# A change to a kernel

A Trainium2 kernel in Tile. Each change is traced through the code before it is run; then its result is given, and at the end why.

## The inputs

From the reference program:

~~~python
kernel_name = 'mk_pixart_seq_d1_seqx_r4_5fe24f'
~~~

The reference program's inputs, by name, type and shape:

~~~text
x: float32 [16, 256, 256]
cond_1024: float32 [16, 256]
ctx_1024: float32 [16, 256, 256]
L0_xcond_W_mod: float32 [256, 1536]
L0_xcond_b_mod: float32 [1536]
L0_xcond_W_qkv: float32 [256, 768]
L0_xcond_b_qkv: float32 [768]
L0_xcond_W_proj: float32 [256, 256]
L0_xcond_b_proj: float32 [256]
L0_xcond_W_qc: float32 [256, 256]
L0_xcond_b_qc: float32 [256]
L0_xcond_W_kvc: float32 [256, 512]
L0_xcond_b_kvc: float32 [512]
L0_xcond_W_cproj: float32 [256, 256]
L0_xcond_b_cproj: float32 [256]
L0_xcond_W_mlp1: float32 [256, 1024]
L0_xcond_b_mlp1: float32 [1024]
L0_xcond_W_mlp2: float32 [1024, 256]
L0_xcond_b_mlp2: float32 [256]
~~~

## The kernel

This version passes the check below. Parts that the changes do not touch are left out, as marked.

~~~python
from collections import defaultdict
from itertools import islice, zip_longest
from contextlib import ExitStack
import concourse.bass as bass
import concourse.tile as tile
from concourse import mybir
from concourse.masks import make_identity
from concourse._compat import with_exitstack
F32 = mybir.dt.float32
F32R = mybir.dt.float32r
AF = mybir.ActivationFunctionType
ALU = mybir.AluOpType
AX = mybir.AxisListType
P = 128
# ... lines 15 to 23 left out
):
    nc = tc.nc
    B, N, H = x.shape
    NH = 16
    HD = H // NH
    SCALE = HD ** -0.5
    NT = N // P
    KC = H // P
    MLP = W_mlp1.shape[1]
    NF = MLP // P
    class InOrder:
        def __init__(self, eng, on):
            self.eng, self.on = eng, on
        def __getattr__(self, op):
            f = getattr(self.eng, op)
            def issue(*a, **k):
# ... lines 40 to 46 stand in the diff
    work = ctx.enter_context(tc.tile_pool(name="work", bufs=2))
    dram = ctx.enter_context(tc.tile_pool(name="dram", bufs=2, space=bass.MemoryType.DRAM))
    psum = ctx.enter_context(tc.tile_pool(name="psum", bufs=2, space=bass.MemoryType.PSUM))
    LONG, SHORT = "gen", "tr"
    ps_turn = [0]
    def ps_gen(name, tag=None):
        if tag is None and ps_turn[0] is not None:
            ps_turn[0] ^= 1
            tag = (SHORT, LONG)[ps_turn[0]]
        tag = tag or SHORT
        return psum.tile([P, 512], F32, tag=tag, name=name, bufs=2)
    wz = const.tile([P, P], F32, name="wz")
    DVE.memset(wz, 0.0)
    ident = const.tile([P, P], F32, name="ident")
# ... lines 61 to 64 left out
    vts = [const.tile([P, NT, NH, 32], F32, name=f"v{i}") for i in range(3)]
# ... lines 66 to 68 left out
    BMOD, BQKV, BQC, BKVC, BM1 = 0, 12, 18, 20, 24
# ... lines 70 to 72 left out
    X = {}
    def tok(ap, b):
        return ap[b].rearrange("(t p) h -> p t h", p=P)
    def load_x(b):
        X[b] = work.tile([P, NT, H], F32, tag="x", name=f"x_{b}", bufs=5)
        SP.dma_start(X[b], tok(x, b))
    brow = const.tile([32, P], F32, name="brow")
    def stage(w_ap, c0, name, tag="pt", bufs=5, t=None, q=SP):
        if t is None:
# ... lines 82 to 90 stand in the diff
    Wqc = wtile("wqc", H)
    Wkc, Wvc, Wcp = wtile("wkc", H), wtile("wvc", H), wtile("wcp", H)
    cpT = const.tile([P, 12, B], F32, name="cpT")
# ... lines 94 to 99 stand in the diff
    cd = dram.tile([1, H], F32, name="cd", bufs=1)
# ... lines 101 to 114 stand in the diff
                          bias.unsqueeze(2).to_broadcast([P, n, B]), ALU.add)
    def cols_wide(dst, w, lhs, bias, name):
        row = work.tile([B, H], F32, tag="xg", name=f"row_{name}")
        pst = ps_gen(f"ps_{name}")
        for k in range(KC):
            PE.matmul(pst[:B, :H], lhs[:, k], w[:, k], start=(k == 0), stop=(k == KC - 1))
        ACT.copy(row, pst[:B, :H])
        yield
        pst = ps_gen(f"psc_{name}")
        for n in range(KC):
            PE.transpose(pst[:, n * B:(n + 1) * B], row[:, n * P:(n + 1) * P], ident[:B, :B])
        DVE.tensor_tensor(dst, pst[:, :KC * B].rearrange("p (n b) -> p n b", b=B),
                          bias.unsqueeze(2).to_broadcast([P, KC, B]), ALU.add)
    def busy(n, where):
        for _ in range(n):
            PE.matmul(where[:, :P], wz, wz, start=True, stop=True)
    ts = [work.tile([P, 2, KC, H], F32, tag="pt", name=f"wf{i}", bufs=5) for i in range(3)]
    wm0, wm1, wk, wq, wv = (ts[i // 2][:, i % 2] for i in range(5))
    dummy = const.tile([P, 2], F32, name="dummy")
# ... lines 134 to 139 stand in the diff
        stage(W_mod, 0, "", t=wm0)
        stage(W_qkv, 0, "", t=wq)
        load_x(1)
        stage(W_qkv, 2 * H, "", t=wv)
    def f_silu():
        ACT.activation(dummy, mhalf, AF.Tanh)
        ACT.activation(th, c_sb, AF.Tanh, scale=0.5)
        DVE.scalar_tensor_tensor(th, th, 1.0, c_sb, ALU.add, ALU.mult)
    def f_turn():
        pst = st[:, 1, 480:]
# ... lines 150 to 152 left out
    def f_brow():
        pst = sp[:, 1, :32]
        PE.transpose(pst[:, :32], brow, ident[:32, :32])
        ACT.copy(bT, pst[:, :32])
    def f_scale():
        cols(cpT[:, 2:4], [wm1], sT, bT[:, BMOD + 2:BMOD + 4], "scale")
    def f_sc1():
        DVE.tensor_scalar(sc1[:, 0], cpT[:, 2:4], 1.0, None, ALU.add)
    def f_shift():
# ... lines 162 to 173 stand in the diff
        bc = const.tile([1, H], F32, name="bc")
        wg, wp = stage(W_mod, 2 * H, "wga", "g", 3), stage(W_proj, 0, "wp_f", "g", 3)
# ... lines 176 to 182 stand in the diff
            PE.matmul(pst[:B, :H], sT[:, k], wg[:, k], start=(k == 0), stop=(k == KC - 1))
        DVE.tensor_tensor(gA[:, 0], pst[:B, :H], bb[:, 0], ALU.add)
        yield
        pst = ps_gen("ps_pb")
        for k in range(KC):
            PE.matmul(pst[:B, :H], bqkv[:, 4 + k], wp[:, k], start=(k == 0), stop=(k == KC - 1))
        DVE.tensor_tensor(gA[:, 1], pst[:B, :H], bb[:, 1], ALU.add)
# ... lines 190 to 195 stand in the diff
                      start=(k == 0), stop=(k == KC - 1))
# ... lines 197 to 210 stand in the diff
        split(Wcp[0], Wcp[1], wcp)
    class Box:
        pass
    def layernorm(src, name):
        o = Box()
        def stats():
            o.st = work.tile([P, NT, 6], F32, tag="bnst", bufs=4, name=f"st_{name}")
            for t in range(NT):
                DVE.bn_stats(o.st[:, t], src()[:, t])
# ... lines 220 to 229 left out
        def apply(eng=E_['LN'].get(name[0])):
# ... lines 231 to 234 left out
            for t in range(NT):
                if eng == "act":
                    ACT.activation(o.xn[:, t], src()[:, t], AF.Identity, bias=nb[:, t:t + 1],
                                   scale=o.rs[:, t:t + 1])
                else:
                    (DVE if eng == "dve" else POOL).tensor_scalar(
                        o.xn[:, t], src()[:, t], o.mv[:, t, 0:1], o.rs[:, t:t + 1],
                        ALU.subtract, ALU.mult)
        o.steps, o.pow = [stats, rstd, apply], pow
        return o
    def transposed(src, name, scale=None, pool=False):
        o = Box()
        def turn():
            o.ps = ps_gen(f"psT_{name}", SHORT)
            for f in range(KC):
                for t in range(NT):
# ... lines 251 to 258 stand in the diff
            else:
                for f in range(KC):
                    ACT.activation(hi[:, f], o.ps[:, f * N:(f + 1) * N], AF.Identity, scale=scale[f])
        def low():
            hi, lo = o.xT
            if scale is None:
                DVE.tensor_tensor(lo.rearrange("p k n -> p (k n)"), o.ps,
                                  hi.rearrange("p k n -> p (k n)"), ALU.subtract)
            else:
# ... lines 268 to 282 stand in the diff
        return o
    def mm3(dst, W, f, xT):
        n = 0
        for k in range(KC):
            for a, b in ((W[0], xT[0]), (W[0], xT[1]), (W[1], xT[0])):
                PE.matmul(dst, a[:, k, f * P:(f + 1) * P], b[:, k],
                          start=(n == 0), stop=(n == 3 * KC - 1))
                n += 1
    def mm3_tok(dst, xT, t, W, kn=KC, start=True, stop=True):
# ... lines 292 to 297 left out
    def lane(o, half):
        rows = slice(half * 64, half * 64 + 64)
        for low in (False, True):
            for f in range(2):
                for k in range(KC):
                    for a, b in (((1, 0),) if low else ((0, 0), (0, 1))):
                        xT, W = o.src.xT, o.W
# ... lines 305 to 314 left out
    def lanes(x, y):
        if x:
            x.ps, x.fresh = ps_gen(f"ps_{x.name}", LONG), True
        return zip_longest(*(lane(o, half) for half, o in enumerate((x, y)) if o))
    def run(steps, n=12):
        for _ in islice(steps, n):
            pass
    def to_stack(W, src, bias, dst, which, name):
        o = Box()
        lo_row = (2, 1)[which]
        o.W, o.src, o.tok, o.name = W, src, False, name
        def first():
            o.ps = ps_gen(f"ps_{name}", LONG)
            mm3(o.ps[:, 0:N], W, 0, src.xT)
        def third():
            mm3(o.ps[:, N:], W, 1, src.xT)
        def second():
            third()
            high()
        def high():
            o.hi = work.tile([P, KC, N], F32R, tag="qkh", name=f"h_{name}", bufs=3)
            for f in range(KC):
                ACT.activation(o.hi[:, f], o.ps[:, f * N:(f + 1) * N], AF.Identity, bias=bias[f])
        def low():
            o.lo = work.tile([P, KC, N], F32R, tag="qkl", name=f"l_{name}", bufs=3)
            for f in range(KC):
                DVE.scalar_tensor_tensor(o.lo[:, f], o.ps[:, f * N:(f + 1) * N], bias[f], o.hi[:, f],
# ... lines 342 to 366 stand in the diff
        o.W, o.src, o.tok, o.name = W, src, True, f"v_{name}"
        def first():
            o.ps = ps_gen(f"psv_{name}", SHORT)
            mm3_tok(o.ps[:, 0:H], src.xT, 0, W)
        def second():
# ... lines 372 to 378 stand in the diff
    X1 = {}
    G = {}
    X2d = dram.tile([B, N, H], F32, name="x2d", bufs=1)
    def load(u):
        if u.kind == "s":
            load_x(u.b)
        else:
            u.ct = work.tile([P, NT, H], F32, tag="c", name=f"c_{u.b}")
            SP.dma_start(u.ct, tok(ctxt, u.b))
    def bc_t(ap):
        return ap.unsqueeze(1).to_broadcast([P, NT, H])
    def build_pre(u):
        b = u.b
        u.mx = None
        if u.kind == "s":
            ln = layernorm(lambda: X[b], f"s{b}")
            u.ln = [ln]
            T = transposed(lambda: ln.xn, f"s{b}", [sc1[:, 0, f, b:b + 1] for f in range(KC)])
            u.T = [T]
            u.K = to_stack(Wk, T, [bqkv[:, 2 + f, b:b + 1] for f in range(KC)], u.k, 1, f"k{b}")
            u.Q = to_stack(Wq, T, [bqkv[:, f, b:b + 1] for f in range(KC)], u.q, 0, f"q{b}")
            u.V = to_v(Wv, T, u.v, f"s{b}")
        else:
            lc = layernorm(lambda: u.ct, f"c{b}")
            lx = layernorm(lambda: X1[b], f"q{b}")
            u.ln = [lc, lx]
# ... lines 405 to 412 stand in the diff
        W = Wp if u.kind == "s" else Wcp
        o = Box()
        def begin():
            if u.kind == "c":
                return
            G[b] = work.tile([P, 2, H], F32, tag="g", name=f"g_{b}", bufs=3)
            SP.dma_start(G[b].rearrange("p a h -> p (a h)"),
                         gd[b, 0:2].rearrange("a h -> (a h)").partition_broadcast(P))
        def gate():
            if u.kind == "c":
# ... lines 423 to 447 stand in the diff
            o.t1 = t1
            ACT.copy(t1.rearrange("p t h -> p (t h)"), o.ps)
        def add():
# ... lines 451 to 457 stand in the diff
                o.out = t1
        def store():
# ... lines 460 to 468 stand in the diff
    def s_tile(u, g, par, t, bank=None, home=sp):
        alone = bank is None
        if alone:
            turn_of_s[0] ^= 1
            bank = turn_of_s[0]
        apart = isinstance(home, tuple)
        for j in range(2):
            PE.matmul((home[bank] if apart else home[:, bank])[:, j * N:(j + 1) * N],
                      u.q[par * 64:par * 64 + 63, 2 * g + j, t * P:(t + 1) * P],
# ... lines 478 to 484 left out
        if alone or apart:
            src = home[bank] if apart else sp[:, bank]
            DVE.tensor_reduce(mx[:, par, g // 2, a, t], src.rearrange("p (j n) -> p j n", j=2),
                              AX.X, ALU.max)
        elif bank == 1:
            DVE.tensor_reduce(mx[:, :, g // 2, a, t], home.rearrange("p r (j n) -> p r j n", j=2),
                              AX.X, ALU.max)
        yield
    def m_part(u, hf):
        pst = ps_gen(f"psm_{u.n}_{hf}", SHORT)
# ... lines 495 to 503 stand in the diff
                      u.k[par * 64:par * 64 + 64, pair, c * P:(c + 1) * P],
                      u.q[par * 64:par * 64 + 64, pair, :], start=True, stop=True)
            if c == 0:
                yield
        yield
    def exp(u, pair):
        u.pt[pair] = work.tile([P, 2, NT, N], F32, tag="pt", name=f"pt_{u.n}_{pair}", bufs=5)
        ACT.activation(u.pt[pair].rearrange("p r c n -> p (r c n)"), st.rearrange("p r n -> p (r n)"),
                       AF.Exp, scale=SCALE)
    later = []
    def exps():
        for f in later:
            f()
        later.clear()
    def in_turn(*pieces):
        for _ in range(2):
            for f in pieces:
                next(f)
    def av_part(u, g):
        if g % 2 == 0:
# ... lines 524 to 542 stand in the diff
        u = Box()
# ... lines 544 to 550 stand in the diff
    def mlp_load(b):
        m = M[b] = Box()
        m.h, m.hT = {}, {}
        m.xt = work.tile([P, NT, H], F32, tag="x", name=f"x2_{b}", bufs=5)
        SP.dma_start(m.xt, tok(X2d, b))
        m.ln = layernorm(lambda: m.xt, f"m{b}")
    def mlp_bias(b):
        POOL.tensor_tensor(M[b].xt, M[b].xt, bc_t(cb), ALU.add)
# ... lines 559 to 563 left out
    def mlp_residual(b):
        m = M[b]
        m.g = work.tile([P, 2, H], F32, tag="g", name=f"gm_{b}", bufs=3)
        SP.dma_start(m.g.rearrange("p a h -> p (a h)"),
                     gd[b, 2:4].rearrange("a h -> (a h)").partition_broadcast(P))
        m.xg = work.tile([P, NT, H], F32, tag="xg", name=f"xmg_{b}")
        DVE.tensor_tensor(m.xg, m.xt, bc_t(m.g[:, 1]), ALU.add)
    def mlp_T(b):
        m = M[b]
        pst = ps_gen(f"psT_m{b}", SHORT)
        for f in range(KC):
# ... lines 575 to 581 stand in the diff
                              cpT[:, 6 + f, b:b + 1], ALU.mult, ALU.add)
        if b in E_['DV']:
            DVE.tensor_copy(hi, y)
        else:
            for f in range(KC):
                ACT.activation(hi[:, f], pst[:, f * N:(f + 1) * N], AF.Identity,
                               bias=cpT[:, 6 + f, b:b + 1], scale=sc1[:, 1, f, b:b + 1])
        DVE.tensor_tensor(lo, y, hi, ALU.subtract)
        m.xT = (hi, lo)
    NCH = NF // 2
    def mlp_first(b, c, park=None):
# ... lines 593 to 601 left out
        M[b].h[c] = ph
    def mlp_gelu(b, c):
        ph = M[b].h.pop(c)
        hf = work.tile([P, 2, N], F32, tag="pt", name=f"hf_{b}_{c}", bufs=5)
        hh = work.tile([P, 2, N], F32R, tag="qkh", name=f"hh_{b}_{c}", bufs=3)
        hl = work.tile([P, 2, N], F32R, tag="qkl", name=f"hl_{b}_{c}", bufs=3)
        for dst in (hf, hh):
# ... lines 609 to 615 left out
        M[b].hT[c] = (hh, hl)
    def mlp_second(b, c):
        m = M[b]
        hT = m.hT.pop(c)
        if c == 0:
            m.po = [(sp, st)[b % 2][:, t, :H] for t in range(NT)]
        for t in range(NT):
            mm3_tok(m.po[t], hT, t, [W2[0][:, 2 * c:2 * c + 2], W2[1][:, 2 * c:2 * c + 2]],
                    kn=2, start=(c == 0), stop=(c == NCH - 1))
        if c == NCH - 1:
# ... lines 626 to 632 stand in the diff
    W1 = [wself[:, 8 * i:8 * i + 8].rearrange("p (k c) h -> p k (c h)", k=KC) for i in range(2)]
    W2 = [big[2][:, 0], big[2][:, 1]]
    def mlp_w1():
        wf = []
        SP.dma_start(cb, cd[0].partition_broadcast(P))
        for j in range(4):
            wf.append(stage(W_mlp1, j * H, f"w1_{j}", "x"))
            yield
# ... lines 641 to 668 left out
    def mlp_w2():
        wf = []
        for j in range(4):
            wf.append(work.tile([P, 2, H], F32, tag="x", name=f"w2_{j}", bufs=5))
# ... lines 673 to 682 left out
        pst = ps_gen("ps_gm")
# ... lines 684 to 691 left out
    at = defaultdict(list)
    w1, w2, rest = mlp_w1(), mlp_w2(), setup_rest()
    u0, u1 = units[:2]
    def one_rows(i):
        for par in range(2):
            SP.dma_start(big[i][par * 64 + 63:par * 64 + 64, 1].bitcast(F32), ones)
    u2 = units[2]
    word = {}
    for n, v in (("0", u0), ("1", u1), ("2", u2)):
# ... lines 701 to 707 left out
        word["L" + n + "e"] = lambda v=v: v.ln[0].steps[2]("act")
        word["T" + n + "a"] = lambda v=v: (v.T[0].turn(), v.T[0].high())
        word["T" + n + "b"] = v.T[0].low
    for n, v in (("0", u0), ("1", u1), ("2", u2)):
        word["T" + n + "t"], word["T" + n + "h"], word["T" + n + "l"] = v.T[0].parts
        word["T" + n + "p"] = v.T[0].low_pool
        for c in "KQ":
            o = getattr(v, c)
# ... lines 716 to 726 stand in the diff
        for h in range(2):
            word[f"m{n}.{h}"] = lambda n=n, h=h: m_part(units[n], h)
    for n in range(3):
        word[f"one{n}"] = lambda n=n: one_rows(n)
    for n in range(3):
        for h, c in enumerate("qk"):
            for e, q in (("", DVE), ("p", POOL)):
                word[f"z{n}{c}{e}"] = lambda n=n, h=h, q=q: q.memset(big[n][:, h].bitcast(F32), 0.0)
    for n in range(40):
        word[f"b{n}"] = lambda n=n: busy(n, sp[:, 0])
        word[f"d{n}"] = lambda n=n: busy(n, ps_gen("ps_warm", SHORT))
        word[f"c{n}"] = lambda n=n: busy(n, st[:, 1])
    for n in (2, 3, 4):
        word[f"ld{n}"] = lambda n=n: load(units[n])
    u3 = units[3]
    for k, f in zip("abpc", (u3.ln[0].steps[0], lambda: u3.ln[0].steps[1](False), u3.ln[0].pow, u3.ln[0].steps[2])):
# ... lines 743 to 749 stand in the diff
    for i in range(3):
        for n, f in (("b", f_b), ("hi", f_hi), ("lo", f_lo)):
            word[n + "qkv"[i]] = lambda f=f, i=i: f(i)
    for w in E_['PRE'].split():
        word[w]()
    for p, ws in E_['SL'].items():
        at[p] += [word[w] for w in ws.split()]
    ACT.on, POOL.on, SP.on = E_['ON']
    at_end = defaultdict(list)
    def end(p, f, *a):
        at_end[p // 16 - 1, p % 16].append(lambda: f(*a))
    for b, ps in enumerate(E_['M']):
# ... lines 762 to 768 stand in the diff
        v, e = unit(n + 1), k
        s = []
        if v:
            s = [s_tile(v, e // 2, par, e % 2, par, home) for par in range(2)]
        if n < 0:
            in_turn(*s)
            return
        t = [t_part(units[n], k, par) for par in range(2)]
        in_turn(*s)
        in_turn(*t)
        later.append(lambda: exp(units[n], k))
    def beat(n, k):
        if n < 0:
            visit(n, k, (st, sp)[k % 2])
            return
        cur, prev, nxt = unit(n), unit(n - 1), unit(n + 1)
# ... lines 785 to 881 stand in the diff
            elif ls:
                ls.ln[0].pow()
                ls.ln[0].steps[2]()
            if early:
                early.ln[1].steps[0]()
            v = unit(n + 5)
            if v and v.kind == "c":
                load(v)
        elif k == 6:
# ... lines 891 to 917 stand in the diff
        for k in range(8):
            beat(n, k)
            for f in at[n, k]:
                f()
            if (n - nu, k) in W1P:
                next(w1, None)
            if (n - nu, k) in W2P:
                next(w2, None)
            for q in (2 * k, 2 * k + 1):
# ... lines 927 to 937 stand in the diff
    mlp_gelu(*chunks[0])
    next(pst)()
    mlp_first(*chunks[5])
    next(pst)()
    for i, (b, c) in enumerate(chunks):
        ACT.on = i < E_['AP']
        if i + 1 < len(chunks):
            mlp_gelu(*chunks[i + 1])
# ... lines 946 to 951 left out
        for _, f in zip(range(1), pst):
# ... lines 953 to 980 left out
def kernel(**inputs):
# ... lines 982 to 988 left out
    for name, a in _layout(inputs).items():
        arrays[f"in_{name}_dram"] = a
        args.append(nc.dram_tensor(f"in_{name}_dram", a.shape, _mybir.dt.from_np(a.dtype), kind="ExternalInput").ap())
    for i, (shape, dtype) in enumerate(_OUTS):
        dt = _mybir.dt.from_np(_np.dtype(dtype))
        args.append(nc.dram_tensor(f"out_{i}_dram", shape, dt, kind="ExternalOutput").ap())
# ... lines 995 to 998 left out
~~~

## The check

Each version is built for the chip and then run in the instruction-level simulator with its race detector on. The run must end, and the outputs must be finite and agree with the reference within bounds. A version can fail by a data race, a semaphore race, a deadlock, NaN or inf, wrong values, a read of memory that it has not written, or a refusal by the build. The simulator fills memory that was never written with NaN and refuses most reads of bytes that still belong to an earlier tile. Tile gives a tile its slot at its first write; tiles of one tag take their slots in the order in which the code first writes them, while other ready work may be reordered; a deadlock over slots is found when the kernel is built. The race detector takes semaphore waits and drains, with what follows from them, as order. Queue order serves between TensorE's matmuls and transposes, except in the row-tile case below; on another engine it does not order a compute instruction's write after an earlier compute instruction's read, whatever the distance. It also counts as data races, when nothing orders them, two engines on one PSUM bank and 32-partition quadrant, reads included; two matmuls from different row tiles of one tiling mode into one bank and quadrant; and two Pool instructions in which different Q7 cores both read or both write the same 16 partitions, the cores being counted from each operand's start partition. A wait on an engine's compute instruction covers its earlier compute instructions. Most reads of SBUF or PSUM bytes last written under another tensor's name are refused, padding included.

## Change 1, to the kernel above

~~~diff
--- before.py
+++ after.py
@@ -40,7 +40,7 @@
                 i = f(*a, **k)
                 return tc.keep_in_program_order(i) if self.on else i
             return issue
-    E_ = {'M': ((-17, -12, -10, -1, 1), (0, 3, 4, 7, 9), (8, 11, 13, 15)), 'CUT': 8, 'LN': {'s': 'pool', 'c': 'pool', 'q': 'pool'}, 'ON': (1, 1, 1), 'L0': -16, 'L1': 1, 'S0': -7, 'A0': 0, 'T0': 1, 'H': (7, 11, 14, 15), 'S1': 5, 'A1': 7, 'L2': 9, 'T1': 9, 'S2': 32, 'AP': 23, 'DV': (0, 1), 'HP': (1, 0), 'BZ': {}, 'AV': {1: [(1, 2), (1, 3)], 9: [(0, 0), (0, 1)]}, 'AHEAD': (0, 0, 0, 0, 0, 2), 'W1P': [(-9, 1), (-8, 1), (-7, 1), (-6, 1), (-5, 1), (-5, 5), (-4, 1), (-4, 3), (-4, 5), (-3, 1), (-3, 3), (-3, 5), (-2, 1)], 'W2P': [(-4, 7), (-3, 0), (-3, 4), (-3, 6), (-3, 7), (-2, 2), (-2, 4), (-2, 6), (-1, 0), (-1, 1)], 'XP': 1, 'IL': 1, 'MF': 0, 'SH': 4, 'RAMP': 1, 'HA': 1, 'MP': 16, 'W': (7, 1, 0, 0), 'PRE': 'z0qp z0kp load rest ld2 one0 silu b12 brow L0a turn L0b b4 L0d scale T0t sc1 hik lok T0h T0l b4 shift b4 hiq L1a L1b bk loq K0a K0b K0x0 K0x1 K0y0p K0y1p L1d T1t K0l T1h K0l0 K0l1 Q0a Q0m bq Q0h Q0x0 Q0y0p Q0x1 Q0y1p T1l Q0l Q0l0 Q0l1 z1kp z1qp K1a K1b hiv lov Q1a Q1b K1x0 K1x1 K1y0 K1y1 K1l K1l0 K1l1 Q1x0 Q1x1 Q1y0 Q1y1 Q1l Q1l0 Q1l1 L2a L2b L2c V0a V0b bv b5 ld3', 'SL': {(-1, 0): 'V1a', (-1, 1): 'T2t T2h T2p vone z2kp z2qp', (-1, 2): 'V1b', (-1, 3): 'rest', (-1,4): 'M0 rest one1 ld4', (-1, 5): 'K2a L3a', (-1, 6): 'K2m L3b L3p L3c', (-1, 7): 'd3 one2 rest', (0, 0): 'd6 rest', (0, 1): 'rest', (0, 2): 'd3', (0, 4): 'rest', (1, 0): 'rest', (1, 2): 'rest', (1, 4): 'rest', (30, 0): 'd3', (30, 1): 'd2', (30, 2): 'd3', (30, 5): 'd3', (31, 1): 'd2'}}
+    E_ = {'M': ((-17, -12, -10, -1, 1), (0, 3, 4, 7, 9), (8, 11, 13, 15)), 'LN': {'s': 'pool', 'c': 'pool', 'q': 'pool'}, 'ON': (1, 1, 1), 'H': (7, 11, 14, 15), 'AP': 23, 'DV': (0, 1), 'HP': (1, 0), 'W1P': [(-9, 1), (-8, 1), (-7, 1), (-6, 1), (-5, 1), (-5, 5), (-4, 1), (-4, 3), (-4, 5), (-3, 1), (-3, 3), (-3, 5), (-2, 1)], 'W2P': [(-4, 7), (-3, 0), (-3, 4), (-3, 6), (-3, 7), (-2, 2), (-2, 4), (-2, 6), (-1, 0), (-1, 1)], 'PRE': 'z0qp z0kp load rest ld2 one0 silu b12 brow L0a turn L0b b4 L0d scale T0t sc1 hik lok T0h T0l b4 shift b4 hiq L1a L1b bk loq K0a K0b K0x K0yp L1d T1t K0l T1h K0s Q0a Q0m bq Q0h Q0x Q0yp T1l Q0l Q0s z1kp z1qp K1a K1b hiv lov Q1a Q1b K1x K1y K1l K1s Q1x Q1y Q1l Q1s L2a L2b L2c V0a V0b bv b5 ld3', 'SL': {(-1, 0): 'V1a', (-1, 1): 'T2t T2h T2p vone z2kp z2qp', (-1, 2): 'V1b', (-1, 3): 'rest', (-1,4): 'M0 rest one1 ld4', (-1, 5): 'K2a L3a', (-1, 6): 'K2m L3b L3p L3c', (-1, 7): 'd3 one2 rest', (0, 0): 'd6 rest', (0, 1): 'rest', (0, 2): 'd3', (0, 4): 'rest', (1, 0): 'rest', (1, 2): 'rest', (1, 4): 'rest', (30, 0): 'd3', (30, 1): 'd2', (30, 2): 'd3', (30, 5): 'd3', (31, 1): 'd2'}}
     PE = InOrder(nc.tensor, True)
     ACT, DVE, POOL, SP = (InOrder(e, True) for e in (nc.scalar, nc.vector, nc.gpsimd, nc.sync))
     const = ctx.enter_context(tc.tile_pool(name="const", bufs=1))
@@ -82,9 +82,17 @@
             t = work.tile([P, KC, H], F32, tag=tag, name=name, bufs=bufs)
         q.dma_start(t, w_ap[:, c0:c0 + H].rearrange("(k p) c -> p k c", p=P))
         return t
+    def apart(w):
+        return w.rearrange("p k (q c) -> p k c q", c=KC)
+    def chunks_of(w):
+        return w.rearrange("p k (c q) -> p k c q", c=KC)
     def split(hi, lo, src, eng=POOL, hp=0):
         (DVE, POOL, ACT)[E_['HP'][hp]].tensor_copy(hi, src) if E_['HP'][hp] < 2 else ACT.copy(hi, src)
         eng.tensor_tensor(lo, src, hi, ALU.subtract)
+    def stage_rows(t, w_ap):
+        for i in range(4):
+            r = i % 2 * P + i // 2 * 64
+            SP.dma_start(t[32 * i:32 * i + 32], w_ap[r:r + 64].rearrange("(g q) c -> q g c", q=32))
     def wtile(name, c):
         return [const.tile([P, KC, c], F32R, name=f"{name}{s}") for s in ("h", "l")]
     Wq, Wk, Wv, Wp = [[wself[:, 4 * i:4 * i + 2], wself[:, 4 * i + 2:4 * i + 4]] for i in range(4)]
@@ -94,6 +102,7 @@
     bqkv = const.tile([P, 6, B], F32, name="bqkv")
     sc1 = const.tile([P, 2, 2, B], F32, name="sc1")
     bT = const.tile([P, 32], F32, name="bT")
+    bP = const.tile([P, 2, 2, KC], F32, name="bP")
     sT = const.tile([P, KC, B], F32, name="sT")
     cb = const.tile([P, H], F32, name="cb")
     gd = dram.tile([B, 4, H], F32, name="gd", bufs=1)
@@ -101,14 +110,14 @@
     st = psum.tile([P, 2, 512], F32, tag="st", name="st", bufs=1)
     sp = psum.tile([P, 2, 512], F32, tag="s", name="s", bufs=1)
     spots = []
-    def cols(dst, src, rhs, bias, name):
+    def cols(dst, src, rhs, bias, name, stack=False):
         pst = st[:, len(spots) % 2, 2 * B * len(spots):]
         spots.append(name)
         n = 0
         for w in src:
             for t in range(w.shape[2] // P):
                 for k in range(KC):
-                    PE.matmul(pst[:, n * B:(n + 1) * B], w[:, k, t * P:(t + 1) * P], rhs[:, k],
+                    PE.matmul(pst[:, n * B:(n + 1) * B], w[:, k, t::2] if stack else w[:, k, t * P:(t + 1) * P], rhs[:, k],
                               start=(k == 0), stop=(k == KC - 1))
                 n += 1
         DVE.tensor_tensor(dst, pst[:, :n * B].rearrange("p (n b) -> p n b", b=B),
@@ -134,6 +143,8 @@
     def f_load():
         X[0] = work.tile([P, NT, H], F32, tag="x", name="x_0", bufs=5)
         ACT.dma_start(X[0], tok(x, 0))
+        for i, r in enumerate((BQKV, BQC)):
+            ACT.dma_start(bP[:, i], bias_rows[r:r + 4].rearrange("(s r) (q c) -> (r q) s c", r=2, c=KC))
         stage(W_mod, H, "", t=wm1)
         SP.dma_start(brow, bias_rows)
         stage(W_qkv, H, "", t=wk)
@@ -162,12 +173,19 @@
         cols(cpT[:, 0:2], [wm0], sT, bT[:, BMOD:BMOD + 2], "shift")
     def f_b(i):
         w = (wq, wk, wv)[i]
-        cols(bqkv[:, 2 * i:2 * i + 2], [w], cpT, bT[:, BQKV + 2 * i:BQKV + 2 * i + 2], "b" + "qkv"[i])
+        cols(bqkv[:, 2 * i:2 * i + 2], [w], cpT, bP[:, 0, i] if i < 2 else bT[:, BQKV + 4:BQKV + 6],
+             "b" + "qkv"[i], i < 2)
     def f_hi(i):
-        ACT.copy((Wq, Wk, Wv)[i][0], (wq, wk, wv)[i])
+        src, dst = (wq, wk, wv)[i], (Wq, Wk, Wv)[i][0]
+        if i < 2:
+            src, dst = apart(src), chunks_of(dst)
+        ACT.copy(dst, src)
     def f_lo(i):
         w = (Wq, Wk, Wv)[i]
-        (POOL if i < 2 else DVE).tensor_tensor(w[1], (wq, wk, wv)[i], w[0], ALU.subtract)
+        if i < 2:
+            POOL.tensor_tensor(chunks_of(w[1]), apart((wq, wk)[i]), chunks_of(w[0]), ALU.subtract)
+        else:
+            DVE.tensor_tensor(w[1], wv, w[0], ALU.subtract)
     def setup_rest():
         gb = work.tile([B, 2, 2, H], F32, tag="pt", name="gb", bufs=5)
         gA, bb = gb[:, 0], gb[:, 1]
@@ -176,7 +194,7 @@
         SP.dma_start(bb[:, 0], b_mod[2 * H:3 * H].partition_broadcast(B))
         SP.dma_start(bb[:, 1], b_proj.partition_broadcast(B))
         SP.dma_start(bc, b_cproj.partition_broadcast(1))
-        wcp = stage(W_cproj, 0, "wcp_f", "x1", 5)
+        wcp = stage(W_cproj, 0, "wcp_f", "x1", 6)
         yield
         pst = ps_gen("ps_ga")
         for k in range(KC):
@@ -190,6 +208,7 @@
         DVE.tensor_tensor(gA[:, 1], gA[:, 1], gA[:, 0], ALU.mult)
         SP.dma_start(gd[:, 0:2], gA)
         yield
+        stage_rows(wp, W_proj)
         pst = ps_gen("ps_cb")
         for k in range(KC):
             PE.matmul(pst[:1, :H], bT[:, BKVC + 2 + k:BKVC + 3 + k], wcp[:, k],
@@ -197,14 +216,15 @@
         DVE.tensor_tensor(bc, pst[:1, :H], bc, ALU.add)
         SP.dma_start(cd, bc)
         yield
+        stage_rows(wcp, W_cproj)
         wkc, wqc = stage(W_kvc, 0, "wkc_f", "g", 3), stage(W_qc, 0, "wqc_f", "c", 2)
-        wvc = stage(W_kvc, H, "wvc_f", "x1", 5)
+        wvc = stage(W_kvc, H, "wvc_f", "x1", 6)
         yield
         split(Wp[0], Wp[1], wp)
         yield
-        split(Wkc[0], Wkc[1], wkc)
-        yield
-        split(Wqc[0], Wqc[1], wqc)
+        split(chunks_of(Wkc[0]), chunks_of(Wkc[1]), apart(wkc))
+        yield
+        split(chunks_of(Wqc[0]), chunks_of(Wqc[1]), apart(wqc))
         yield
         split(Wvc[0], Wvc[1], wvc)
         yield
@@ -251,8 +271,8 @@
                     PE.transpose(o.ps[:, f * N + t * P:f * N + (t + 1) * P],
                                  src()[:, t, f * P:(f + 1) * P], ident)
         def high():
-            hi = work.tile([P, KC, N], F32R, tag="xTh", name=f"xTh_{name}", bufs=5)
-            lo = work.tile([P, KC, N], F32R, tag="xTl", name=f"xTl_{name}", bufs=5)
+            hi = work.tile([P, KC, N], F32R, tag="xTh", name=f"xTh_{name}", bufs=4)
+            lo = work.tile([P, KC, N], F32R, tag="xTl", name=f"xTl_{name}", bufs=4)
             o.xT = (hi, lo)
             if scale is None:
                 ACT.copy(hi.rearrange("p k n -> p (k n)"), o.ps)
@@ -268,15 +288,20 @@
                 for f in range(KC):
                     DVE.scalar_tensor_tensor(lo[:, f], o.ps[:, f * N:(f + 1) * N], scale[f],
                                              hi[:, f], ALU.mult, ALU.subtract)
-        def low_pool():
-            hi, lo = o.xT
-            y = work.tile([P, KC, N], F32, tag="y", name=f"y_{name}", bufs=2)
+        def full():
+            o.y = work.tile([P, KC, N], F32, tag="y", name=f"y_{name}", bufs=1)
             if scale is None:
-                ACT.copy(y.rearrange("p k n -> p (k n)"), o.ps)
+                ACT.copy(o.y.rearrange("p k n -> p (k n)"), o.ps)
             else:
                 for f in range(KC):
-                    ACT.activation(y[:, f], o.ps[:, f * N:(f + 1) * N], AF.Identity, scale=scale[f])
-            POOL.tensor_tensor(lo, y, hi, ALU.subtract)
+                    ACT.activation(o.y[:, f], o.ps[:, f * N:(f + 1) * N], AF.Identity, scale=scale[f])
+        def rest_pool():
+            hi, lo = o.xT
+            POOL.tensor_tensor(lo, o.y, hi, ALU.subtract)
+        def low_pool():
+            full()
+            rest_pool()
+        o.full, o.rest_pool = full, rest_pool
         o.parts = [turn, high, low]
         o.low_pool = low_pool
         o.turn, o.high, o.low = turn, high, low_pool if pool else low
@@ -342,25 +367,21 @@
                                          ALU.add, ALU.subtract)
         def low_pool():
             o.lo = work.tile([P, KC, N], F32R, tag="qkl", name=f"l_{name}", bufs=3)
-            y = work.tile([P, KC, N], F32, tag="A", name=f"y_{name}", bufs=1)
+            y = work.tile([P, KC, N], F32, tag="y", name=f"y_{name}", bufs=1)
             for f in range(KC):
                 ACT.activation(y[:, f], o.ps[:, f * N:(f + 1) * N], AF.Identity, bias=bias[f])
             POOL.tensor_tensor(o.lo, y, o.hi, ALU.subtract)
-        def send(f, part, q=SP):
-            row = f * 64 + ((0, 3 - lo_row)[part] if part < 2 else lo_row)
-            q.dma_start(dst[row:row + 4 * HD - 3:4].bitcast(F32), (o.hi if part < 2 else o.lo)[:, f].bitcast(F32))
-        def send_all():
-            for part in range(3):
-                for f in range(KC):
-                    send(f, part)
+        def send(part, q=SP):
+            row = (0, 3 - lo_row, lo_row)[part]
+            q.dma_start(dst[row:row + 4 * 31 + 1:4].bitcast(F32), (o.hi if part < 2 else o.lo).bitcast(F32))
         o.send = send
         o.parts = [first, second, low]
         o.third = third
         o.low_pool = low_pool
         o.high, o.low = high, low
-        o.send_high = lambda: [send(f, part) for part in range(2) for f in range(KC)]
-        o.send_low = lambda: [send(f, 2) for f in range(KC)]
-        o.steps = [first, second, lambda: (low(), send_all())]
+        o.send_high = lambda: [send(part) for part in range(2)]
+        o.send_low = lambda: send(2)
+        o.steps = [first, second]
         return o
     def to_v(W, src, vt, name):
         o = Box()
@@ -372,7 +393,7 @@
             mm3_tok(o.ps[:, H:], src.xT, 1, W)
             keep()
         def keep():
-            ACT.copy(vt[:, :, :, 0:HD], o.ps.rearrange("p (t h i) -> p t h i", t=NT, h=NH))
+            ACT.copy(vt[:, :, :, 0:2 * HD:2], o.ps.rearrange("p (t h i) -> p t h i", t=NT, h=NH))
         o.steps = [first, second]
         o.keep = keep
         return o
@@ -405,8 +426,8 @@
             Tc = transposed(lambda: lc.xn, f"c{b}", pool=True)
             Tx = transposed(lambda: lx.xn, f"q{b}", pool=True)
             u.T = [Tc, Tx]
-            u.K = to_stack(Wkc, Tc, [bT[:, BKVC + f:BKVC + f + 1] for f in range(KC)], u.k, 1, f"kc{b}")
-            u.Q = to_stack(Wqc, Tx, [bT[:, BQC + f:BQC + f + 1] for f in range(KC)], u.q, 0, f"qc{b}")
+            u.K = to_stack(Wkc, Tc, [bP[:, 1, 1, f:f + 1] for f in range(KC)], u.k, 1, f"kc{b}")
+            u.Q = to_stack(Wqc, Tx, [bP[:, 1, 0, f:f + 1] for f in range(KC)], u.q, 0, f"qc{b}")
             u.V = to_v(Wvc, Tc, u.v, f"c{b}")
     def build_post(u):
         b, name = u.b, f"{u.kind}{u.b}"
@@ -423,25 +444,32 @@
                 return
             o.xg = work.tile([P, NT, H], F32, tag="xg", name=f"xg_{b}")
             POOL.tensor_tensor(o.xg, X[b], bc_t(G[b][:, 1]), ALU.add)
-        def turn(hf):
-            o.ps = ps_gen(f"psA{hf}_{name}", SHORT)
-            for t in range(NT):
-                for r in range(2):
-                    PE.transpose(o.ps[:, (2 * t + r) * P:(2 * t + r + 1) * P],
-                                 u.oT[hf][:, r, t * P:(t + 1) * P], ident)
-        def norm(hf):
-            if hf == 0:
-                o.A = work.tile([P, NT, H], F32, tag="A", name=f"A_{name}", bufs=1)
-            pv = o.ps.rearrange("p (x h c) -> p x h c", x=4, h=4)
-            rc = work.tile([P, 4, 4, 1], F32, tag="rc", name=f"rc{hf}_{name}")
-            DVE.reciprocal(rc, pv[:, :, :, HD:HD + 1])
-            A = o.A.rearrange("p t (r f) -> p (t r) f", r=2)[:, :, 64 * hf:64 * hf + 64]
-            DVE.tensor_tensor(A.rearrange("p x (h i) -> p x h i", h=4),
-                              pv[:, :, :, 0:HD], rc.to_broadcast([P, 4, 4, HD]), ALU.mult)
-        aT = transposed(lambda: o.A, f"a{name}", pool=True)
+        def pull(G):
+            if G == 0:
+                o.U = work.tile([P, KC, N], F32, tag="U", name=f"U_{name}")
+            SP.dma_start(o.U[64 * G:64 * G + 64], u.oT[0:P - 1:2, G])
+        def sums():
+            o.S = work.tile([64, 64], F32, tag="S", name=f"S_{name}")
+            SP.dma_start(o.S, u.oT[1:98:32])
+        def recip():
+            DVE.reciprocal(o.S, o.S)
+        def spread():
+            o.rd = dram.tile([2, 4, 2 * N], F32, tag="rd", name=f"rd_{name}")
+            SP.dma_start(o.rd.rearrange("g h n -> h g n"), o.S)
+        def back():
+            o.R = work.tile([P, KC, N], F32, tag="R", name=f"R_{name}", bufs=1)
+            SP.dma_start(o.R, o.rd.rearrange("g h n -> (g h) n").unsqueeze(1).to_broadcast([8, HD, 2 * N]))
+        def norm():
+            POOL.tensor_tensor(o.U, o.U, o.R, ALU.mult)
+        aT = Box()
+        def high():
+            aT.xT = [work.tile([P, KC, N], F32R, tag=f"xT{c}", name=f"xT{c}_a{name}", bufs=4) for c in "hl"]
+            DVE.tensor_copy(aT.xT[0], o.U)
+        def low():
+            POOL.tensor_tensor(aT.xT[1], o.U, aT.xT[0], ALU.subtract)
         def proj(t):
             if t == 0:
-                o.ps = ps_gen(f"psP_{name}")
+                o.ps = ps_gen(f"psP_{name}", SHORT)
             mm3_tok(o.ps[:, t * H:(t + 1) * H], aT.xT, t, W)
         def end():
             t1 = work.tile([P, NT, H], F32, tag="t1", name=f"t1_{name}")
@@ -451,7 +479,7 @@
             t1 = o.t1
             if u.kind == "s":
                 POOL.tensor_tensor(t1, t1, bc_t(G[b][:, 0]), ALU.mult)
-                X1[b] = work.tile([P, NT, H], F32, tag="x1", name=f"x1_{b}", bufs=5)
+                X1[b] = work.tile([P, NT, H], F32, tag="x1", name=f"x1_{b}", bufs=6)
                 POOL.tensor_tensor(X1[b], o.xg, t1, ALU.add)
             else:
                 POOL.tensor_tensor(t1, t1, X1[b], ALU.add)
@@ -460,9 +488,9 @@
             if u.kind == "c":
                 SP.dma_start(tok(X2d, b), o.out)
         o.W, o.src, o.tok, o.name = W, aT, True, f"P_{name}"
-        o.aT, o.begin, o.gate, o.turn, o.norm, o.proj, o.end, o.add, o.store = aT, begin, gate, turn, norm, proj, end, add, store
+        o.begin, o.gate, o.proj, o.end, o.add, o.store = begin, gate, proj, end, add, store
+        o.pull, o.sums, o.recip, o.spread, o.back, o.norm, o.high, o.low = pull, sums, recip, spread, back, norm, high, low
         u.post = o
-        o.hurry = u.kind == "s" and b in (0, B - 1)
     def heads(g):
         return [(par, 2 * g + j) for j in range(2) for par in range(2)]
     turn_of_s = [0]
@@ -495,9 +523,7 @@
         PE.transpose(pst[:16, :P], u.mx[:, hf].rearrange("p r a t -> p (r a t)"), ident)
         m = work.tile([16, P], F32R, tag="m", name=f"m_{u.n}_{hf}", bufs=1)
         ACT.mul(m, pst[:16, :P], -1.0)
-        for par in range(2):
-            SP.dma_start(u.q[par * 64 + 63:par * 64 + 64, 4 * hf:4 * hf + 4, :].bitcast(F32),
-                         m[par * 8:(par + 1) * 8].bitcast(F32))
+        SP.dma_start(u.q[63:P:64, 4 * hf:4 * hf + 4, :].bitcast(F32), m.bitcast(F32))
     def t_part(u, pair, par):
         for c in range(NT):
             PE.matmul(st[:, par, c * N:(c + 1) * N],
@@ -524,19 +550,18 @@
             u.po = ps_gen(f"o_{u.n}_{g}", SHORT).rearrange("p (g n) -> p g n", g=2)
         for c in range(NT):
             for h in range(4):
-                par, pair = g % 2, g // 2 * 4 + h
+                par, pair = h // 2, 2 * g + h % 2
                 PE.matmul(u.po[h * 32:(h + 1) * 32, g % 2], u.v[:, c, par * 8 + pair], u.pt[pair][:, par, c],
                           start=(c == 0), stop=(c == NT - 1), tile_position=(0, h * 32))
         if g % 2 == 1:
-            oT = work.tile([P, 2, N], F32, tag="oT", name=f"oT_{u.n}_{g}")
-            last = u.n == nu - 1 and g == 3
-            (DVE.tensor_copy if last else ACT.copy)(oT.rearrange("p g n -> p (g n)"),
-                                                    u.po.rearrange("p g n -> p (g n)"))
-            u.oT.append(oT)
-    seq = [("s", b) for b in range(4)]
+            if g == 1:
+                u.oT = work.tile([P, 2, 2, N], F32, tag="oT", name=f"oT_{u.n}", bufs=1)
+            ACT.copy(u.oT[:, g // 2].rearrange("p g n -> p (g n)"), u.po.rearrange("p g n -> p (g n)"))
+    AHEAD = 5
+    seq = [("s", b) for b in range(AHEAD)]
     for b in range(B):
-        if b + 4 < B:
-            seq.append(("s", b + 4))
+        if b + AHEAD < B:
+            seq.append(("s", b + AHEAD))
         seq.append(("c", b))
     units = []
     for n, (kind, b) in enumerate(seq):
@@ -544,7 +569,7 @@
         u.n, u.kind, u.b = n, kind, b
         u.qk, u.v = big[n % 3], vts[n % 3]
         u.q, u.k = u.qk[:, 0], u.qk[:, 1]
-        u.oT, u.pt = [], {}
+        u.pt = {}
         units.append(u)
     nu = len(units)
     M = {}
@@ -575,7 +600,7 @@
             for t in range(NT):
                 PE.transpose(pst[:, f * N + t * P:f * N + (t + 1) * P],
                              m.ln.xn[:, t, f * P:(f + 1) * P], ident)
-        y = work.tile([P, KC, N], F32, tag="y", name=f"xTf_m{b}", bufs=2)
+        y = work.tile([P, KC, N], F32, tag="y", name=f"xTf_m{b}", bufs=1)
         hi, lo = (Wkc, Wqc)[b % 2]
         for f in range(KC):
             DVE.tensor_scalar(y[:, f], pst[:, f * N:(f + 1) * N], sc1[:, 1, f, b:b + 1],
@@ -626,7 +651,7 @@
             t1 = work.tile([P, NT, H], F32, tag="t1", name=f"mt_{b}")
             for t in range(NT):
                 DVE.tensor_tensor(t1[:, t], m.po[t], m.g[:, 0], ALU.mult)
-            y = work.tile([P, NT, H], F32, tag="x1", name=f"y_{b}", bufs=5)
+            y = work.tile([P, NT, H], F32, tag="x1", name=f"y_{b}", bufs=6)
             DVE.tensor_tensor(y, m.xg, t1, ALU.add)
             SP.dma_start(tok(out, b), y)
     W1P, W2P = E_['W1P'], E_['W2P']
@@ -716,11 +741,9 @@
             word[c + n + "l"] = o.parts[2]
             word[c + n + "m"], word[c + n + "h"] = o.third, o.high
             word[c + n + "p"] = o.low_pool
-            for f in range(KC):
-                for q, k in enumerate("xyl"):
-                    word[f"{c}{n}{k}{f}"] = lambda o=o, q=q, f=f: o.send(f, q)
-                    word[f"{c}{n}{k}{f}p"] = lambda o=o, q=q, f=f: o.send(f, q, POOL)
-            word[c + n + "s"] = lambda o=o: [o.send(f, q) for f in range(KC) for q in range(3)]
+            for q, k in enumerate("xys"):
+                word[c + n + k] = lambda o=o, q=q: o.send(q)
+                word[c + n + k + "p"] = lambda o=o, q=q: o.send(q, POOL)
     for n in range(2):
         for i in range(16):
             word[f"s{n}.{i}"] = lambda n=n, i=i: in_turn(s_tile(units[n], i // 4, i // 2 % 2, i % 2))
@@ -743,7 +766,7 @@
         word["L3" + k] = f
     word["M0"] = lambda: m_part(u0, 0)
     word["rest"] = lambda: next(rest, None)
-    word["vone"] = lambda: [POOL.memset(v[:, :, :, HD:], 1.0) for v in vts]
+    word["vone"] = lambda: [POOL.memset(v[:, :, :, 1:2 * HD:2], 1.0) for v in vts]
     for n, f in (("load", f_load), ("silu", f_silu), ("turn", f_turn), ("brow", f_brow),
                  ("scale", f_scale), ("sc1", f_sc1), ("shift", f_shift)):
         word[n] = f
@@ -762,7 +785,7 @@
         for p, f in zip(ps, (mlp_load, mlp_bias, mlp_stats, mlp_apply, mlp_T)):
             end(p, f, b)
     for c, p in enumerate(E_['H']):
-        end(p, mlp_first, 0, c, (("c", 2), ("x1", 5))[c // 2])
+        end(p, mlp_first, 0, c, (("c", 2), ("x1", 6))[c // 2])
     def unit(n):
         return units[n] if 0 <= n < nu else None
     def visit(n, k, home=sp):
@@ -785,97 +808,109 @@
         q2, q3, q4 = (v if v and v.n >= m else None
                       for v, m in zip(map(unit, (n + 2, n + 3, n + 4)), (1, 2, 3)))
         p1, p2, p3 = (v and v.post for v in map(unit, (n - 1, n - 2, n - 3)))
-        whole = n > nu - 4
-        if n - 2 > nu - 5:
-            p2 = None
-        if n - 3 > nu - 5 or p3 and p3.hurry:
-            p3 = None
-        q3T = q3
+        alone = n > nu - 3
         lc = q4 if q4 and q4.kind == "c" else None
         ls = q4 if q4 and q4.kind == "s" else None
         lx = q3 if q3 and q3.kind == "c" else None
-        late = lx and lx.b in (0, 1, B - 2, B - 1)
-        early = lc if lc and lc.b not in (0, 1, B - 2, B - 1) else None
+        late = lx and lx.b in (0, B - 1)
+        early = lc if lc and lc.b not in (0, B - 1) else None
         if k == 0 and q2:
             q2.K.high()
             q2.K.send_high()
-        if k == 2 and p2:
-            p2.end()
+        if k == 2 and q2 and n:
+            q2.V.keep()
         if k == 4 and q2:
             q2.Q.high()
             q2.Q.send_high()
-        if k == 6 and q2:
-            q2.V.keep()
-        light = k == 6 and nxt and 0 <= n < nu - 4 and not lx
-        visit(n, k, (sp[:, 0], ps_gen("s1", SHORT)) if light else sp)
+        if k == 6:
+            if q2 and not n:
+                q2.V.keep()
+            if p2:
+                p2.end()
+        visit(n, k)
         if k == 0:
             if cur:
                 m_part(cur, 1)
             exps()
             if prev:
-                av_part(prev, 2)
                 av_part(prev, 3)
+            if q3:
+                q3.T[0].turn()
             if q2:
                 q2.K.low()
                 q2.K.send_low()
             if p3:
                 p3.add()
+            if p2:
+                p2.norm()
             if ls and n > 0:
                 load(ls)
+        elif k == 1:
+            exps()
+            run(lanes(q2 and q2.Q, q2 and n and q2.V))
+            if prev:
+                p1.pull(1)
+                p1.sums()
+            if q3:
+                q3.T[0].high()
+            if p2:
+                p2.high()
+                p2.low()
             if lc:
                 lc.ln[0].steps[0]()
-            if p1:
-                p1.gate()
-        elif k == 1:
-            exps()
-            run(lanes(q2 and q2.Q, p2))
-            if lc:
                 lc.ln[0].steps[1]()
                 lc.ln[0].steps[2]()
         elif k == 2:
             exps()
-            if prev:
-                p1.turn(1)
-            if q3T:
-                q3T.T[0].turn()
-                q3T.T[0].high()
-            if prev:
-                p1.norm(1)
-            if p2 and p2.hurry:
-                p2.add()
+            if cur:
+                av_part(cur, 0)
+            if q3 and q3.kind == "s":
+                q3.T[0].low()
+            elif q3:
+                q3.T[0].full()
+                q3.T[0].rest_pool()
+            if late:
+                for f in lx.ln[1].steps:
+                    f()
+            if p1:
+                p1.gate()
         elif k == 3:
             exps()
-            if q3T and q3T.kind == "s":
-                q3T.T[0].low()
-            run(lanes(q2 and q2.V, q2 and q2.Q))
-            if q3T and q3T.kind == "c":
-                q3T.T[0].low()
+            if alone and p2:
+                p2.proj(0)
+                p2.proj(1)
+            elif n:
+                run(lanes(p2, q2 and q2.Q))
+            else:
+                run(lanes(q2.V, q2.Q))
+            if prev:
+                p1.recip()
+                p1.spread()
         elif k == 4:
             if nxt:
                 m_part(nxt, 0)
             exps()
             if cur:
-                av_part(cur, 0)
                 av_part(cur, 1)
-            if prev:
-                p1.aT.turn()
-                p1.aT.high()
+            if lx:
+                lx.T[1].turn()
             if q2:
                 q2.Q.low()
                 q2.Q.send_low()
             if p3:
                 p3.store()
-            if late:
-                for f in lx.ln[1].steps:
-                    f()
             if ls and not late:
                 ls.ln[0].steps[0]()
                 ls.ln[0].steps[1](False)
         elif k == 5:
             exps()
-            run(lanes(q3 and q3.K, q2 and q2.V))
+            run(lanes(q3 and q3.K, (None if alone else p2) if n else q2.V))
+            if cur:
+                cur.post.pull(0)
             if prev:
-                p1.aT.low()
+                p1.back()
+            if lx:
+                lx.T[1].high()
             if ls and late:
                 for f in ls.ln[0].steps:
                     f()
@@ -891,27 +926,19 @@
             exps()
             if cur:
                 cur.post.begin()
-                cur.post.turn(0)
+                av_part(cur, 2)
             if lx:
-                lx.T[1].turn()
-                lx.T[1].high()
+                lx.T[1].full()
+                lx.T[1].rest_pool()
             if early:
                 early.ln[1].steps[1]()
                 early.ln[1].steps[2]()
-            if prev and whole:
-                p1.proj(0)
-                p1.proj(1)
         elif k == 7:
             exps()
-            run(lanes(None if whole else p1, q3 and q3.K))
-            if prev and whole:
-                p1.end()
-                p1.add()
-                p1.store()
-            if cur:
-                cur.post.norm(0)
-            if lx:
-                lx.T[1].low()
+            run(lanes(q3 and q3.V, q3 and q3.K))
+            if n == nu - 1:
+                p2.add()
+                p2.store()
     ps_turn[0] = None
     for n in range(-1, nu):
         ACT.on = E_['ON'][0] or n >= nu - 1
@@ -927,11 +954,12 @@
                 for f in at_end[n - nu, q]:
                     f()
     last = units[-1]
-    av_part(last, 2)
     av_part(last, 3)
-    o = last.post
-    pst = iter([lambda: o.turn(1), lambda: o.norm(1),
-                lambda: (o.aT.turn(), o.aT.high()), o.aT.low,
+    o, o1 = last.post, units[-2].post
+    pst = iter([lambda: (o.pull(1), o.sums()), lambda: (o1.norm(), o1.high(), o1.low()),
+                lambda: (o.recip(), o.spread()), lambda: o1.proj(0), lambda: o1.proj(1),
+                lambda: (o1.end(), o1.add(), o1.store(), o.back()), lambda: None,
+                lambda: (o.norm(), o.high(), o.low()), lambda: None,
                 lambda: o.proj(0), lambda: o.proj(1), lambda: (o.end(), o.add(), o.store())])
     chunks = [(b, c) for b in range(B) for c in range(NCH)]
     mlp_first(*chunks[4])
~~~

### Trace

1. The hunks in order.
- E_: the word list shrinks and the sends become per part.
- apart, chunks_of and stage_rows: new views and a row permutation for wp and wcp.
- bP: a new [P,2,2,KC] const. cols gains a stack mode; f_b, f_hi and f_lo use even/odd columns.
- setup_rest: wp and wcp are reloaded in place; tag x1 goes to 6 bufs.
- transposed: xTh and xTl drop to 4 bufs, y to 1; low_pool splits into full and rest_pool.
- send moves both f at once; V sits in even columns and ones in odd.
- build_post: pull, sums, recip, spread, back and norm replace turn and norm (tags U, S, R, DRAM rd). proj takes a PSUM tile explicitly from SHORT.
- m_part uses one DMA; av_part regroups heads; oT becomes one tile of 4 KiB.
- AHEAD is 5; the beat schedule and the tail are rewritten.

2. Does the new send match the new weight columns? N=H=256, KC=2. The destination has 32 rows (step 4) by 8 pairs; the source has 128 partitions by 2 chunks. Flat equality gives 8·rho+pair = 2p+c. `apart` puts source column 2q+c at chunk c, column q. So original column 8·rho+pair lands at row 4·rho plus the part offset. The removed code put f·128+8·rho'+pair at f·64+4·rho'; with rho=16f+rho' these are equal. Biases: "(s r) (q c) -> (r q) s c" gives partition 64r+q, chunk c, column 128r+2q+c, the same map. The stacked matmul `w[:, k, t::2]` yields column 2p+t. This closes.

3. Does the attention layout match wp? av_part g, slot h uses head 8(h//2)+2g+h%2; row 32h+2i holds value i, odd rows the sum. pull(G) takes rows 0,2,..,126 to U row 64G+16h+i, chunk r, with g=2G+r. The feature is 128(h//2)+64G+32r+16(h%2)+i. stage_rows block j=2G+h//2 starts at 128(j%2)+64(j//2) and adds 32g+q with q=16(h%2)+i. These are the same.

4. Sums: oT[1:98:32] flattens to (h,G,r,n), 4096 values, as does S [64,64]. rd is written as h,g,n and read as (g h), each row repeated 16 times, which reproduces U's rows. The odd rows exist because vone writes 1:2*HD:2 and keep writes 0:2*HD:2, 32 columns together. Values agree.

5. Do the exps precede their use? av g needs pairs 2g and 2g+1. av 0 at k=2, av 1 at k=4, av 2 at k=6 and av 3 at the next k=0 each follow `exps()` of the needed pairs. At most three pt tiles live against 5 bufs. oT has one slot: unit n is last read by pull(1) and sums at (n+1,1), while the next first write is at (n+1,4).

6. LONG slots, 2 bufs, in a middle trip: Q is live from k=1 to its low at 4, P from 3 to end at 6, K from 5 to low at the next 0, V from 7 to keep at the next 2. Never more than two are live, and each third allocation follows a release in the code. At n=0, V starts at k=3 instead and is kept at k=6; P is absent, so the count holds.

7. SHORT slots, 2 bufs, middle trip. At k=0 po of group 2 and the psm tile; av_part(prev,3) frees po before T[0].turn. At k=2 T and the new po; `low` or `full` frees T. At k=4 m_part takes a tile beside po, and ACT.mul frees it; av 1 then frees po. T[1].turn waits to k=6, beside po of group 2. Two at most, so the middle trips are sound.

8. SHORT slots at the end: does `alone` add a tenant? `alone = n > nu - 3` holds for n=nu-2. There, k=2 runs `av_part(cur, 0)`, whose `u.po = ps_gen(f"o_{u.n}_{g}", SHORT)` is written by PE. k=3 runs `p2.proj(0)` and `p2.proj(1)`, with p2 = unit nu-4; `o.ps = ps_gen(f"psP_{name}", SHORT)` is written by PE. Then k=4 begins with `if nxt: m_part(nxt, 0)`, nxt = unit nu-1, and `pst = ps_gen(f"psm_{u.n}_{hf}", SHORT)`. That is a third live tile of a tag with `bufs=2`.

9. Can either earlier tile be freed before the psm transpose? po is read only by the ACT.copy in `av_part(cur, 1)`, which comes after m_part in the same beat and needs the AV matmuls of group 1. Those are PE instructions issued after the transpose, and PE is `InOrder(nc.tensor, True)`, so they cannot move ahead. psP is read by `ACT.copy(t1..., o.ps)` in end, called at k=6, also behind m_part in ACT's kept order. The transpose waits for a slot; both releases wait for instructions behind it. The cycle is closed.

10. Might the removed code have had the same count? It ran av 0 and av 1 together after m_part at k=4, so po was not live over m_part. The split of av 0 to k=2 is what makes the third tenant. At n=nu-1, nxt is None, so no such tile is wanted there. LONG would have been idle, but psP and psm both name SHORT.

11. Remaining places. The tile changes add about half a KiB net: xT −4, x1 +2, y −2, A −2, U +4, R +2, S +0.5. The full total cannot be formed from the printed parts. wp is reread by stage_rows only after ps_pb; Tile orders the overwrite after that matmul's read. Row tiles in lanes keep separate PSUM tiles within one `lanes` call. No data fault is seen.

12. The arithmetic and layouts agree. The slot cycle in tag "tr" at beat (nu-2, 4) holds on every schedule, because PE order, ACT's kept order and tag order are fixed, and a slot deadlock is found at build. The forecast is a deadlock, met before any value is computed.

Verdict before the run: it deadlocks (chance of passing: 6 in 100).

### Result

The version deadlocked.

~~~text
DeadlockException: Deadlock detected!
Tile psm_31_0_9982 (needed by I-9983, InstMatmult from kernel.py::40) is waiting for a slot of tag 'tr' of pool 'psum' (bufs=2); all of that tag's slots are held by o_30_0_9921, psP_c12_9948.
If the tiles on a line above must be live at the same time, raise bufs= for their tag or give some of them another tag.
  line 1023, in kernel: with _tile.TileContext(nc, schedule_with_timeline_sim=True) as tc:
~~~

## Trying a fix

Steps 8 and 9 found this fault. `psm_31_0_9982` is their third tenant, the transpose `I-9983` of `m_part(nxt, 0)`; `o_30_0_9921` and `psP_c12_9948` hold both slots of 'tr'. The lone projections need a bank elsewhere: 'gen', which has a slot free for them in those beats.

~~~diff
--- before.py
+++ after.py
@@ -468,7 +468,7 @@
         def low():
             POOL.tensor_tensor(aT.xT[1], o.U, aT.xT[0], ALU.subtract)
-        def proj(t):
+        def proj(t, tag=SHORT):
             if t == 0:
-                o.ps = ps_gen(f"psP_{name}", SHORT)
+                o.ps = ps_gen(f"psP_{name}", tag)
             mm3_tok(o.ps[:, t * H:(t + 1) * H], aT.xT, t, W)
         def end():
@@ -878,5 +878,5 @@
             exps()
             if alone and p2:
-                p2.proj(0)
+                p2.proj(0, LONG)
                 p2.proj(1)
             elif n:
~~~

At beats 30 and 31 no K, Q or V remains, and the last lane projection left 'gen' at (29, 6). So psP takes a free slot there, and 'tr' holds only the AV tile and psm. A left-out `mlp_first` that uses 'gen' would make two tenants at most in beat 31. The tail keeps 'tr'. What stays open is a later fault in the tail or in values, which the deadlock would have hidden. Chance of passing: 77 in 100.

The patched version was refused by the build.

~~~text
ValueError: Unable to balance aps with more than 3 dims for APs rd_s0_929 and S_s0_872 with shapes [4, 2, 8, 64] and [64, 1, 1, 64]; aps [[512, 4], [2048, 2], [64, 8], [1, 64]] and [[64, 64], [1, 1], [1, 1], [1, 64]]
  Generated at kernel.py:40
  line 1023, in kernel: with _tile.TileContext(nc, schedule_with_timeline_sim=True) as tc:
~~~

### A second try, on top of the first

The deadlock over 'tr' is gone; a fault it hid now shows. The refused DMA is that of `spread`. `sums` fills S in the order (h, g, r, n), so its 64 rows are 4 by 2 by 8, of 64 columns each. `rd` is stored as g, h, n, and its view `"g h n -> h g n"` has steps 512 and 2048, which do not merge. Cutting its 512-long run into S's rows gives the printed [4, 2, 8, 64]: four dimensions, where three are the limit. The rearranged `spread` of the change sets it off. A repair must settle the order where each transfer keeps three. `sums` can do so with one DMA for each g: [4, 8, 64] into 32 rows. S and rd then have one flat order, and `back` needs no edit.

~~~diff
--- before.py
+++ after.py
@@ -451,10 +451,11 @@
         def sums():
             o.S = work.tile([64, 64], F32, tag="S", name=f"S_{name}")
-            SP.dma_start(o.S, u.oT[1:98:32])
+            for G in range(2):
+                SP.dma_start(o.S[32 * G:32 * G + 32], u.oT[1:98:32, G])
         def recip():
             DVE.reciprocal(o.S, o.S)
         def spread():
             o.rd = dram.tile([2, 4, 2 * N], F32, tag="rd", name=f"rd_{name}")
-            SP.dma_start(o.rd.rearrange("g h n -> h g n"), o.S)
+            SP.dma_start(o.rd.rearrange("g h (x c) -> (g h x) c", c=64), o.S)
         def back():
             o.R = work.tile([P, KC, N], F32, tag="R", name=f"R_{name}", bufs=1)
~~~

S row 32g+8h+x now holds piece x of head row h in group g, exactly rd's order, so both sides of `spread` are [64, 64]. The reciprocal is elementwise and ignores the order. `back` should balance as [8, 16, 512] if R's last two dimensions merge, as those of `send` evidently did. One more DMA per unit writes disjoint rows. Slots do not change. Races and values have still not been run, which is the larger risk. Chance of passing: 70 in 100.

The patched version passed the check.

The pass confirms both repairs in the check; it was not run on a chip. The patch cures both faults. It costs one more transfer: `sums` issues two DMAs per unit. "'tr' holds only the AV tile and psm" is true at k=4 of beat 30, not throughout both beats: the `d` words and `mlp_T` also take that tag. What the forecast says of a `mlp_first` on 'gen' is a guess at left-out lines.

## Why change 1 failed

The deciding rule is that kept program order and two slots close a cycle when each holder's releasing read stands behind the waiting instruction. It comes from the `InOrder` lines, `bufs=2` and the build's report together. Before the change, AV groups 0 and 1 both ran after `m_part` at k=4, and the late projections ran at k=6 and ended at k=7, so neither tile was live over it.

The deadlock hid a second fault, in `spread`. Its rule is that the two sides of one DMA, once cut into common pieces, may have at most three dimensions; it comes from the second message. The value order was right, but the h-and-g exchange left two DRAM steps that do not merge, and S's 64-column rows cut the run once more. The removed code had no such transfer.

On a chip. The build stops while the instructions are being ordered, so no program exists and nothing reaches a chip.

The trace in hindsight. The forecast of a deadlock was right, and steps 8 and 9 decided it. The sequence gives nu=32 and unit 28 = c12, so p2 at n=30 is right.

Step 4's order of values holds, but it did not count the dimensions of the DMA in `spread`; that second fault showed only once the deadlock was gone. Its cure keeps `rd` and `back` and changes the row order of S.

Step 7 is false in "T[1].turn waits to k=6": `lx.T[1].turn()` is called at k=4, read by `high` at 5 and by `full` at 6. The tile is live until then beside group 2's po, so the count of two still holds.

Step 10 gives only half of the reason. The removed code also ran `p1.proj` at k=6 and `p1.end` at k=7, so psP was not live over m_part either. The early proj was needed for the fault as well as the split of av 0.

Step 11's "Row tiles in lanes keep separate PSUM tiles" rests partly on left-out lines of `lane`. The patched version leaves the layouts of steps 2 and 3 as they were, and it passed.

To carry over. When a schedule change moves a PSUM tile's first write or last read, recount the live tiles of its tag in the special last beats too. Where a tile must wait for a slot, check that at least one holder's last use can run without the waiting instruction. Follow kept program order and data dependences together, since the chain may pass from one engine to another. For a DMA that permutes dimensions, count what is left after merging and cutting both sides, besides checking that the values land in the right place.
